# A change to a kernel

A Trainium2 kernel in raw Bass. Each change is traced through the code before it is run; then its result is given, and at the end why.

## The inputs

From the reference program:

~~~python
kernel_name = 'mk_xattn_ffn_d4_seqx_r8_1cff67'
~~~

The reference program's inputs, by name, type and shape:

~~~text
x: float32 [2, 256, 512]
ctx_4096: float32 [2, 512, 512]
mask_BxSxS2_ff0: float32 [2, 256, 512]
mask_SxS2_bk0: bool [256, 512]
L0_xattn_wq: float32 [512, 4096]
L0_xattn_wk: float32 [512, 1024]
L0_xattn_wv: float32 [512, 1024]
L0_xattn_wo: float32 [4096, 512]
L0_ffn_w12: float32 [1024, 512]
L0_ffn_b12: float32 [1024]
L0_ffn_w3: float32 [512, 512]
L0_ffn_b3: float32 [512]
L1_xattn_Wq: float32 [1536, 512]
L1_xattn_Wk: float32 [384, 512]
L1_xattn_Wv: float32 [384, 512]
L1_xattn_Wo: float32 [512, 1536]
L1_ffn_W_base: float32 [512, 512]
L1_ffn_b_base: float32 [512]
L1_ffn_W_router: float32 [8, 512]
L1_ffn_b_router: float32 [8]
L1_ffn_lora_A: float32 [8, 512, 16]
L1_ffn_lora_B: float32 [8, 16, 512]
L2_xattn_Wq: float32 [512, 4096]
L2_xattn_Wk: float32 [512, 512]
L2_xattn_Wv: float32 [512, 512]
L2_xattn_Wo: float32 [4096, 512]
L2_ffn_A: float32 [64, 16, 512]
L2_ffn_B: float32 [64, 512, 16]
L2_ffn_Wr: float32 [64, 512]
L3_xattn_w_q: float32 [512, 512]
L3_xattn_w_k: float32 [128, 512]
L3_xattn_w_v: float32 [128, 512]
L3_xattn_w_out: float32 [512, 512]
L3_ffn_W1: float32 [2048, 512]
L3_ffn_b1: float32 [2048]
L3_ffn_W2: float32 [512, 2048]
L3_ffn_b2: float32 [512]
~~~

## The kernel

This version passes the check below. Parts that the changes do not touch are left out, as marked.

~~~python
from contextlib import ExitStack
import numpy as np
import concourse.bass as bass
from concourse import mybir
ALU = mybir.AluOpType
ACT = mybir.ActivationFunctionType
AX = mybir.AxisListType
F32 = mybir.dt.float32
F32R = mybir.dt.float32r
BF16 = mybir.dt.bfloat16
U8 = mybir.dt.uint8
P = 128
B, SQ, SK, D = 2, 256, 512, 512
T = B * SQ
C = B * SK
DK = D // P
TT = T // P
HG = 4
NEG = -3.0e38
F32_MAX = 3.4028234663852886e38
# ... lines 21 to 26 stand in the diff
        self.self_keys = self_keys
        self.keys = SK + (SQ if self_keys else 0)
        self.kt = self.keys // P
        self.parts = 3 if self_keys else 2
        self.kv_tiles = 3 * self.parts
# ... lines 32 to 43 stand in the diff
def program(nc, A, out):
    ctx = ExitStack()
    with ctx:
        base = nc.sbuf_base
        base = base() if callable(base) else base
        base = (base + 31) // 32 * 32
        def at(name, shape, dt, kb):
            return nc.alloc_sbuf_tensor_at(name, shape, dt, offset=base + int(kb * KB))
        def sem(name):
            return ctx.enter_context(nc.semaphore(name))
        x = at("x", [P, TT, D], F32, 0)
        xn = at("xn", [P, TT, D], F32, 8)
        xT = [at("xT_hi", [P, DK, T], F32R, 16), at("xT_lo", [P, DK, T], F32R, 24)]
        cT = [at("cT_hi", [P, DK, C], F32R, 32), at("cT_lo", [P, DK, C], F32R, 48)]
        W = {"q": [at("wq_hi", [P, 4, 512], F32R, 64), at("wq_lo", [P, 4, 512], F32R, 72)],
             "o": [at("wo_hi", [P, 4, 512], F32R, 80), at("wo_lo", [P, 4, 512], F32R, 88)],
             "kv": [at("wkv_hi", [P, 4, 256], F32R, 96), at("wkv_lo", [P, 4, 256], F32R, 100)]}
        raw_big = at("raw_big", [P, 4, 512], F32, 104)
        raw_kv = at("raw_kv", [P, 4, 256], F32, 112)
        RAW = {"q": raw_big, "o": raw_big, "kv": raw_kv}
        ident = at("ident", [P, P], F32, 116)
        st = at("st", [P, TT, 6], F32, 116.5)
        mv = at("mv", [P, TT, 2], F32, 116.625)
        veps = at("veps", [P, TT], F32, 116.6875)
        rstd = at("rstd", [P, TT], F32, 116.71875)
        mhalf = at("mhalf", [P, TT], F32, 116.75)
        one = at("one", [P, 1], F32, 117)
        nmax = at("nmax", [P, TILES], F32, 116.8125)
        rsum = at("rsum", [P, TILES], F32, 116.875)
        rinv = at("rinv", [P, TILES], F32, 116.9375)
        R0 = 117.5
        craw = at("craw", [P, DK, C], F32, R0)
        class Space:
            pass
        def attention_space(l):
            s = Space()
            o = R0
            def take(name, shape, dt):
                nonlocal o
                size = int(np.prod(shape[1:])) * 4
                a = at(f"{l.name}_{name}", shape, dt, o)
                o += size / KB
                return a
            s.q = [take("q_hi", [P, HG, T], F32R), take("q_lo", [P, HG, T], F32R)]
            s.k = [take("k_hi", [P, B, l.keys], F32R), take("k_lo", [P, B, l.keys], F32R)]
# ... lines 89 to 97 stand in the diff
        SP = {l.name: attention_space(l) for l in (L0, L1, L2)}
        l3x = at("l3_x", [P, 4, T], F32R, R0)
        l3v = at("l3_v", [P, C // P, 4, 2, 16], F32R, R0 + 8)
        l3pt = [[at(f"l3_pt{i}_{n}", [P, 4, SQ], F32R, R0 + 12 + 8 * i + 4 * j) for j, n in enumerate(("hi", "lo"))]
                for i in range(2)]
        l3p = at("l3_p", [P, 4, SK], F32, R0 + 28)
        l3mask = at("l3_mask", [P, 2, SK], F32, R0 + 36)
        l3m8 = at("l3_m8", [P, 2, SK], U8, R0 + 40)
        l3sel = at("l3_sel", [P, 2], F32, R0 + 41)
        l3ot = [at(f"l3_ot_{n}", [P, 4, T], F32R, R0 + 42 + 8 * j) for j, n in enumerate(("hi", "lo"))]
        l3y = [[at(f"l3_y{g}_{n}", [P, C], F32R, R0 + 58 + 8 * g + 4 * j) for j, n in enumerate(("hi", "lo"))]
               for g in range(4)]
        l3t = at("l3_t", [P, 2, 512], F32R, 8)
        l3k = at("l3_k", [P, 2, 512], F32, 12)
        f_rowb = at("f_rowb", [P, 512], F32, R0)
        f0_b12 = at("f0_b12", [P, 8], F32, R0 + 2)
        f0_nb = at("f0_nb", [P, 8], F32, R0 + 2.25)
        f0_e = at("f0_e", [P, 2, 512], F32, R0 + 3)
        f0_s = at("f0_s", [P, 512], F32, R0 + 7)
        f0_g = at("f0_g", [P, 512], F32, R0 + 9)
        f_h = [at("f_h_hi", [P, 4, T], F32R, R0 + 11), at("f_h_lo", [P, 4, T], F32R, R0 + 19)]
        f1_br = at("f1_br", [P, 8], F32, R0 + 2)
        f1_z = at("f1_z", [P, TT, 8], F32, R0 + 3)
        f1_zs = at("f1_zs", [P, TT, 8], F32, R0 + 3.25)
        f1_c = at("f1_c", [P, TT, 8], F32, R0 + 3.5)
        f1_tau = at("f1_tau", [P, TT], F32, R0 + 3.75)
        f1_w = at("f1_w", [P, TT, 8], F32, R0 + 4)
        f1_h = at("f1_h", [P, TT, P], F32, R0 + 5)
        f1_ht = [at("f1_ht_hi", [P, T], F32R, R0 + 7), at("f1_ht_lo", [P, T], F32R, R0 + 9)]
        f2_s = at("f2_s", [P, TT, 64], F32, R0)
        f2_a = at("f2_a", [P, TT, 64], F32, R0 + 1)
        f2_b = at("f2_b", [P, TT, 64], F32, R0 + 2)
        f2_g = at("f2_g", [P, TT, 64], F32, R0 + 3)
        f2_m = at("f2_m", [P, TT, 2, 8], F32, R0 + 4)
        f2_nm = at("f2_nm", [P, TT], F32, R0 + 4.25)
        f2_sum = at("f2_sum", [P, TT], F32, R0 + 4.5)
        f2_r = at("f2_r", [P, TT], F32, R0 + 4.75)
        f2_tok = at("f2_tok", [P, 2, TT, 512], F32, R0 + 5)
        f2_h = [[at(f"f2_h{c}_{n}", [P, 4, T], F32R, R0 + 21 + 16 * c + 8 * j) for j, n in enumerate(("hi", "lo"))]
# ... lines 137 to 167 left out
        ps_s = [ctx.enter_context(nc.psum_tensor(f"ps_s{i}", [P, 2, 512], F32)) for i in range(2)]
        ps_t = [ctx.enter_context(nc.psum_tensor(f"ps_t{i}", [P, 512], F32)) for i in range(3)]
        ps_o = ctx.enter_context(nc.psum_tensor("ps_o", [P, 512], F32))
        ring = [ps_s[0][:, 0, :], ps_s[0][:, 1, :], ps_s[1][:, 0, :], ps_s[1][:, 1, :]]
# ... lines 172 to 183 left out
        g_full = sem("gemm_tile_full")
# ... lines 185 to 194 left out
        s_T = sem("probs_turned")
# ... lines 196 to 205 left out
        class Start:
            def __init__(self, g, hi, tile, piece, unit, q, kv, o, ra):
                self.g, self.hi, self.tile, self.piece, self.unit = g, hi, tile, piece, unit
                self.q, self.kv, self.o, self.ra = q, kv, o, ra
        counts = {n: 0 for n in ("g", "hi", "tile", "piece", "unit", "q", "kv", "o", "ra")}
# ... lines 211 to 215 left out
        def attention_counts(l):
            n = l.groups
            kv = n // l.kv_every
            phase(l.name, g=kv * l.kv_tiles + n * 8, hi=kv * l.kv_hi + n * HG, tile=n * TILES,
                  piece=n * TILES * len(l.pieces), unit=n * UNITS, q=n, kv=kv, o=n,
                  ra=n * (HG + 2) if l.rope else 0)
# ... lines 222 to 243 left out
        def load(sp, role, n, src, before, parts=P, cols=512, tiles=4):
            if before is not None:
                sp.wait_ge(w_rdy[before[0]], before[1] * 8)
            sp.dma_start(RAW[role][0:parts, 0:tiles, 0:cols], src).then_inc(w_in[role], 16)
        def split(pool, role, n, used, piece, parts=P, cols=512):
            if piece == 0:
                pool.wait_ge(w_in[role], n * 16 + 16)
                if used is not None:
                    pool.wait_ge(g_full, used)
            w = RAW[role][0:parts, piece, 0:cols]
            hi = W[role][0][0:parts, piece, 0:cols]
            lo = W[role][1][0:parts, piece, 0:cols]
            pool.tensor_tensor(hi, w, one[0:parts, 0:1].to_broadcast([parts, cols]), ALU.mult).then_inc(w_rdy[role], 1)
            pool.wait_ge(w_rdy[role], n * 8 + (2 * piece + 1))
            pool.tensor_tensor(lo, w, hi.bitcast(F32), ALU.subtract).then_inc(w_rdy[role], 1)
        def split_all(pool, role, n, used, parts=P, cols=512):
            for piece in range(4):
                split(pool, role, n, used, piece, parts, cols)
        class Norm:
            def __init__(self, i):
                self.i, self.c = i, START[f"ln{i}"]
            def dve(self, e, link):
# ... lines 266 to 275 left out
                if self.i:
                    e.wait_ge(g_full, self.c.g)
# ... lines 278 to 289 left out
        def turn_pe(e, src, g):
            for d in range(4):
                if g + d > 3:
                    e.wait_ge(g_free, g + d - 3)
                for t in range(TT):
                    mm = e.transpose(ring[(g + d) % 4][:, t * P:(t + 1) * P], src[:, t, d * P:(d + 1) * P], ident[:, :])
                mm.then_inc(g_full, 1)
        def hi_act(e, dst, src, g, scale=1.0):
            e.wait_ge(g_full, g + 1)
            e.activation(dst, src, ACT.Copy, scale=scale).then_inc(g_hi, 1)
        def lo_dve(e, dst, hi, src, hin, scale=1.0):
            e.wait_ge(g_hi, hin + 1)
            if scale == 1.0:
                e.tensor_tensor(dst, src, hi.bitcast(F32), ALU.subtract).then_inc(g_free, 1)
                return
            e.scalar_tensor_tensor(out=dst, in0=src, scalar=scale, in1=hi.bitcast(F32),
# ... lines 306 to 312 left out
        class Attention:
# ... lines 314 to 364 left out
            def pe(self, e):
                l, c, sp = self.l, self.c, self.s
                hd = l.hd
                def body(e, it, last):
# ... lines 369 to 371 left out
                    for s in range(self.per):
# ... lines 373 to 376 left out
                        for hh in range(HG):
# ... lines 378 to 381 left out
                            mm.then_inc(g_full, 1)
                            n += 1
                        if s == 0:
                            e.wait_ge(w_rdy["kv"], it * 8 + (8 * c.kv + 8))
                            for w in (0, hd):
                                for src, lo in [(cT, b * SK) for b in range(B)] + ([(xT, 0)] if l.self_keys else []):
                                    o = bank(n, q0)
                                    for d in range(DK):
                                        mm = passes(e, o[0:hd, :], planes(W["kv"], slice(None), d, slice(w, w + hd)),
                                                    planes(src, slice(None), d, slice(lo, lo + 512)), d == 0, d == DK - 1)
                                    mm.then_inc(g_full, 1)
                                    n += 1
                        def turn_values(j):
                            e.wait_ge(g_free, q0 + (HG + l.parts + j + 1))
                            for t in range(4):
                                mm = e.transpose(ps_t[j][:, t * P:t * P + hd], xn[0:hd, j, t * P:(t + 1) * P],
                                                 ident[0:hd, 0:hd])
                            mm.then_inc(g_full, 1)
                        def scores(i):
                            u, qt = i // 2, i % 2
                            b, hh = u // HG, u % HG
                            if i < 2:
                                out = HG + 2 * l.parts if s == 0 else HG
                                if l.rope:
                                    out = HG + l.parts + i
                                e.wait_ge(g_free, q0 + out)
                            else:
                                e.wait_ge(s_exp, g * TILES + (c.tile + i - 1))
                            q = planes(sp.q, slice(0, hd), hh, slice(b * SQ + qt * P, b * SQ + (qt + 1) * P))
                            for j, (lo, w) in enumerate([(0, SK)] + ([(SK, SQ)] if l.self_keys else [])):
                                mm = passes(e, ps_s[i % 2][:, j, 0:w], q,
                                            planes(sp.k, slice(0, hd), b, slice(lo, lo + w)), True, True)
                            mm.then_inc(s_S, 1)
                        def turn(i):
                            e.wait_ge(s_scl[i % 2], g * (TILES // 2) + (c.tile // 2 + i // 2 + 1))
                            for j, (k0, nk) in enumerate(l.pieces):
                                p = i * len(l.pieces) + j
                                if i == 0 and j == 0 and s == 0:
                                    e.wait_ge(g_free, o0)
                                if p >= 3:
# ... lines 422 to 428 stand in the diff
                            np_ = len(l.pieces)
                            e.wait_ge(s_tlo, g * (TILES * np_) + (c.piece + (2 * u + 2) * np_))
                            if u >= (2 if l.rope else 1):
                                e.wait_ge(s_olo, g * UNITS + (c.unit + u - (1 if l.rope else 0)))
                            for k in range(l.kt):
                                mm = passes(e, out_of(l, u)[0:hd, :], planes(sp.v, slice(None), b, k, slice(0, hd)),
                                            planes(sp.pt[u % 2], slice(None), k, slice(None)), k == 0, k == l.kt - 1)
                            mm.then_inc(s_pv, 1)
                        def project(t):
                            for hh in range(HG):
                                if t == 0 and hh == 0:
                                    e.wait_ge(w_rdy["o"], g * 8 + (8 * c.o + 8))
                                    e.wait_ge(s_olo, g * UNITS + (c.unit + HG))
                                    e.wait_ge(s_exp, g * TILES + (c.tile + TILES - 1))
                                if t == 2 and hh == 0:
                                    e.wait_ge(s_olo, g * UNITS + (c.unit + UNITS - 1))
                                if t == 2 and hh == HG - 1:
                                    e.wait_ge(s_olo, g * UNITS + (c.unit + UNITS))
# ... lines 447 to 465 stand in the diff
                        project(3)
                self.loop(e, body)
            def act(self, e):
                l, c, sp = self.l, self.c, self.s
                hd = l.hd
                def body(e, it, last):
                    def swap(r, g, ra):
                        e.wait_ge(g_full, g + (r + 1))
                        if r >= 2:
                            e.wait_ge(s_ra, ra + (r - 1))
                        for p0, p1 in ((0, 64), (64, 0)):
                            e.activation(sp.rb[p0:p0 + 64, r % 2, :], ring[r % 4][p1:p1 + 64, :], ACT.Copy)\
                                .then_inc(s_swap, 1)
                    for s in range(self.per):
                        g = self.grp(it, s)
                        q0 = self.q_start(it, s)
                        if l.rope:
                            ra0 = it * (HG + 2) + c.ra
                            swap(0, q0, ra0)
                            for r, dst in enumerate(rotated_tiles(sp, 0)):
                                if r + 1 < HG + B:
                                    swap(r + 1, q0, ra0)
                                e.wait_ge(s_ra, ra0 + (r + 1))
                                e.activation(dst, sp.ra[:, r % 2, :], ACT.Copy, scale=l.scale if r < HG else 1.0)\
                                    .then_inc(g_hi, 1)
                        else:
                            for hh in range(HG):
                                hi_act(e, sp.q[0][0:hd, hh, :], ring[hh][0:hd, :], q0 + hh, l.scale)
                            if s == 0:
# ... lines 495 to 513 stand in the diff
                                        e.wait_ge(s_pv, g * UNITS + (c.unit + u - 1))
                                for m, (k0, nk) in enumerate(l.pieces):
                                    p = j * np_ + m
                                    e.wait_ge(s_T, g * (TILES * np_) + (c.piece + p + 1))
                                    e.activation(sp.pt[u % 2][0][:, k0:k0 + nk, qt * P:(qt + 1) * P],
                                                 ps_t[p % 3][:, 0:nk * P].rearrange("p (k q) -> p k q", q=P),
                                                 ACT.Copy).then_inc(s_thi, 1)
                            if s == 0 and i < 2:
                                for j in ((0,), range(1, l.parts))[i]:
# ... lines 523 to 530 stand in the diff
            def dve(self, e, link):
                l, c, sp = self.l, self.c, self.s
                hd = l.hd
                def body(e, it, last):
                    def rotate(r, g, ra):
                        b2 = B if r < HG else 1
                        def v3(a):
                            return a.rearrange("p (b t) -> p b t", b=b2)
                        def tab(t):
                            a = t[:, 0:512 // b2]
                            return a.rearrange("p (b t) -> p b t", b=1) if b2 == 1 else \
                                a.unsqueeze(1).to_broadcast([P, b2, SQ])
                        if r >= 2:
                            e.wait_ge(g_free, g + (r - 1))
                        e.wait_ge(s_swap, ra * 2 + (2 * r + 2))
                        ra_, rb_ = v3(sp.ra[:, r % 2, :]), v3(sp.rb[:, r % 2, :])
                        e.tensor_tensor(ra_, v3(ring[r % 4]), tab(sp.cos), ALU.mult).then_inc(s_rot, 1)
                        e.tensor_tensor(rb_, rb_, tab(sp.sin), ALU.mult).then_inc(s_rot, 1)
                        e.wait_ge(s_rot, ra * 2 + (2 * r + 2))
                        e.tensor_tensor(sp.ra[:, r % 2, :], sp.ra[:, r % 2, :], sp.rb[:, r % 2, :], ALU.add).then_inc(s_ra, 1)
                    np_ = len(l.pieces)
                    for s in range(self.per):
                        g = self.grp(it, s)
                        q0, o0 = self.q_start(it, s), self.o_start(it, s)
                        h0 = self.hi_start(it, s)
                        if l.rope:
                            ra0 = it * (HG + 2) + c.ra
                            rotate(0, q0, ra0)
                            for r, (dst, hi) in enumerate(zip(rotated_tiles(sp, 1), rotated_tiles(sp, 0))):
                                if r + 1 < HG + B:
                                    rotate(r + 1, q0, ra0)
                                e.wait_ge(s_ra, ra0 + (r + 1))
                                lo_dve(e, dst, hi, sp.ra[:, r % 2, :], h0 + r, l.scale if r < HG else 1.0)
                        else:
                            for hh in range(HG):
                                lo_dve(e, sp.q[1][0:hd, hh, :], sp.q[0][0:hd, hh, :], ring[hh][0:hd, :], h0 + hh, l.scale)
                            if s == 0:
                                for n, ((dst, src), (hi, _)) in enumerate(zip(k_tiles(l, sp, 1), k_tiles(l, sp, 0)), HG):
                                    lo_dve(e, dst, hi, src, h0 + n)
                        if s == 0:
                            for j in range(l.parts):
# ... lines 572 to 583 stand in the diff
                                e.tensor_tensor(ot[1], out_of(l, u)[0:hd, :], ot[0].bitcast(F32), ALU.subtract).then_inc(s_olo, 1)
                            if i < TILES:
# ... lines 586 to 595 stand in the diff
                                else:
                                    e.tensor_reduce(nmax[:, i:i + 1], ps_flat(i)[:, 0:l.keys], AX.X, ALU.max,
# ... lines 598 to 611 stand in the diff
                                    e.wait_ge(s_thi, g * (TILES * np_) + (c.piece + p + 1))
                                    pt = [a[:, k0:k0 + nk, qt * P:(qt + 1) * P] for a in sp.pt[u % 2]]
                                    e.tensor_tensor(pt[1], ps_t[p % 3][:, 0:nk * P].rearrange("p (k q) -> p k q", q=P),
                                                    pt[0].bitcast(F32), ALU.subtract).then_inc(s_tlo, 1)
                        for t in range(TT):
                            e.wait_ge(g_full, o0 + (t + 1))
                            e.wait_ge(g_free, o0)
                            e.tensor_tensor(x[:, t, :], ring[t], x[:, t, :], ALU.add).then_inc(g_free, 1)
                self.loop(e, body)
        def out_of(l, u):
            return ps_s[1][:, 1, 0:SQ] if l.rope and u % 2 else ps_o[:, 0:SQ]
        def ps_flat(i):
            return ps_s[i % 2][:, :, :].rearrange("p a n -> p (a n)")
        def rotated_tiles(sp, plane):
            return [sp.q[plane][:, hh, :] for hh in range(HG)] + [sp.k[plane][:, b, :] for b in range(B)]
        def k_tiles(l, sp, plane):
            hd = l.hd
            out_ = [(sp.k[plane][0:hd, b, 0:SK], ring[(HG + b) % 4][0:hd, :]) for b in range(B)]
            return out_ + [(sp.k[plane][0:hd, :, SK:l.keys],
                            ring[(HG + 2) % 4][0:hd, :].rearrange("p (b t) -> p b t", b=B))]
        def v_tile(l, sp, plane, j):
            hd = l.hd
            if j < B:
                return sp.v[plane][:, j, 0:4, 0:hd], ps_t[j][:, :].rearrange("p (t d) -> p t d", d=P)[:, :, 0:hd]
            return (sp.v[plane][:, :, 4:6, 0:hd],
                    ps_t[j][:, :].rearrange("p (b t d) -> p b t d", b=B, d=P)[:, :, :, 0:hd])
        def ring_of(n, c):
            return ring[(c.g + n) % 4]
        def take_bank(e, n, c):
            if c.g + n > 3:
                e.wait_ge(g_free, c.g + n - 3)
            return ring_of(n, c)
        def token_gemm(e, n, c, a, b, kts, width=512):
            for t in range(TT):
                o = take_bank(e, n + t, c)
                for k in kts:
                    mm = passes(e, o[:, 0:width], a(k, t), b(k), k == kts[0], k == kts[-1])
                mm.then_inc(g_full, 1)
        def add_to_x(e, n, c):
            for t in range(TT):
                e.wait_ge(g_full, c.g + n + t + 1)
# ... lines 653 to 661 left out
        def f0_sp(e):
            load(e, "q", c0.q, A["f0_w12"][0], ("o", c0.o))
            e.wait_ge(g_full, c0.g - 4)
# ... lines 665 to 673 left out
        def f0_pe(e):
            for j in range(4):
                for role in ("q", "o"):
# ... lines 677 to 682 left out
                    mm.then_inc(g_full, 1)
# ... lines 684 to 687 left out
        def f0_act(e):
            for j in range(4):
                e.wait_ge(g_full, c0.g + 2 * j + 1)
# ... lines 691 to 693 left out
                e.activation(f0_e[:, j % 2, :], ring_of(2 * j, c0), ACT.Exp, bias=f0_nb[:, j:j + 1],
# ... lines 695 to 697 left out
        def f0_dve(e, link):
            e.wait_ge(s_lay, LAY["f0"])
            e.tensor_scalar(f0_nb[:, :], f0_b12[:, :], -1.0, None, ALU.mult).then_inc(s_f0s, 1)
            for j in range(4):
# ... lines 702 to 706 left out
                e.wait_ge(g_full, c0.g + 2 * j + 2)
# ... lines 708 to 716 left out
        def f1_sp(e):
            load(e, "kv", c1.kv, A["f1_wa"], ("kv", c1.kv), cols=136)
            load(e, "q", c1.q, A["f1_wb"], ("o", c1.o))
            e.wait_ge(g_full, c1.g - 4)
# ... lines 721 to 729 left out
        def f1_pe(e):
# ... lines 731 to 736 left out
            for t in range(TT):
                mm = e.transpose(o[:, t * P:(t + 1) * P], f1_h[:, t, :], ident[:, :])
            mm.then_inc(g_full, 1)
            e.wait_ge(g_free, c1.g + 9)
            e.wait_ge(w_rdy["o"], 8 * (c1.o + 1))
            for t in range(TT):
# ... lines 743 to 745 left out
                mm.then_inc(g_full, 1)
        def f1_act(e):
            hi_act(e, f1_ht[0][:, :], ring_of(8, c1), c1.g + 8)
        def f1_dve(e, link):
            e.wait_ge(s_lay, LAY["f1"])
            for t in range(TT):
                e.wait_ge(g_full, c1.g + t + 1)
# ... lines 753 to 788 left out
        def f2_pe(e):
# ... lines 790 to 795 left out
            mm.then_inc(g_full, 1)
# ... lines 797 to 807 left out
        def f2_act(e):
            for t in range(TT):
                e.wait_ge(s_f2m, 1)
                e.activation(f2_g[:, t, :], f2_s[:, t, :], ACT.Exp, bias=f2_nm[:, t:t + 1]).then_inc(s_f2e, 1)
            for half in range(2):
                turn_act(e, c2.g + 9 + 4 * half, c2.hi + 4 * half, f2_h[half])
        def f2_dve(e, link):
            e.wait_ge(g_full, c2.g + 1)
            e.tensor_copy(f2_s[:, :, :].rearrange("p t k -> p (t k)"), ring_of(0, c2)[:, 0:256]).then_inc(g_free, 1)
            e.wait_ge(g_free, c2.g + 1)
            for src, k, dst in ((f2_s, 0, f2_a), (f2_a, 1, f2_b)):
                for t in range(TT):
                    last = e.max(f2_m[:, t, k, :], src[:, t, :])
                link(last)
                for t in range(TT):
                    last = e.match_replace(dst[:, t, :], f2_m[:, t, k, :], src[:, t, :], -F32_MAX)
# ... lines 824 to 833 left out
            for half in range(2):
                for t in range(TT):
                    n = 1 + 4 * half + t
                    e.wait_ge(g_full, c2.g + n + 1)
# ... lines 838 to 847 left out
        def l3_sp(e):
            load(e, "kv", c3.kv, A["l3_wkv"][0], ("kv", c3.kv), cols=192)
            load(e, "q", c3.q, A["l3_wq"][0], ("o", c3.o))
            e.wait_ge(g_full, c3.g - 4)
# ... lines 852 to 860 left out
        def l3_pool(e):
# ... lines 862 to 866 left out
            for G in range(2):
                if G == 1:
                    split_all(e, "o", c3.o + 1, c3.g + L3_G)
                for i in range(L3_TILES):
                    e.wait_ge(s3["rec"], G * L3_TILES + i + 1)
                    e.tensor_tensor(l3p[:, i % 4, :], l3p[:, i % 4, :], rinv[:, i % TILES:i % TILES + 1].to_broadcast([P, SK]),
# ... lines 873 to 877 left out
        def l3_out(u):
            return ps_s[0][:, 1, 0:SQ] if u % 2 else ps_o[:, 0:SQ]
        def l3_pe(e):
            for G in range(2):
                n = L3_G * G
                e.wait_ge(w_rdy["kv"], 8 * (c3.kv + G + 1))
                for lo, hi in ((0, P), (P, 192)):
                    for b in range(B):
                        o = take_bank(e, n, c3)
                        for d in range(DK):
                            mm = passes(e, o[0:hi - lo, :], planes(W["kv"], slice(None), d, slice(lo, hi)),
                                        planes(cT, slice(None), d, slice(b * SK, (b + 1) * SK)), d == 0, d == DK - 1)
                        mm.then_inc(g_full, 1)
                        n += 1
                for b in range(B):
                    o = take_bank(e, n, c3)
                    e.wait_ge(g_free, c3.g + n - 1)
                    for t in range(4):
                        mm = e.transpose(o[:, t * 64:(t + 1) * 64], l3k[0:64, b, t * P:(t + 1) * P], ident[0:64, 0:64])
                    mm.then_inc(g_full, 1)
                    n += 1
                e.wait_ge(w_rdy["q"], 8 * (c3.q + G + 1))
                for m in range(4):
# ... lines 901 to 904 left out
                    mm.then_inc(g_full, 1)
                    n += 1
                e.wait_ge(g_free, c3.g + n)
                k0, u0 = G * L3_TILES, G * L3_UNITS
                for i in range(L3_PIPE):
                    if i < L3_TILES:
                        m, g, b, qt = l3_tile(i)
                        if i >= 2:
                            e.wait_ge(s3["max"], k0 + i - 1)
                        for y in range(2):
                            mm = e.matmul(ps_s[i % 2][:, 0, :], l3x[:, m, b * SQ + qt * P:b * SQ + (qt + 1) * P],
                                          l3y[g][y][:, b * SK:(b + 1) * SK], start=y == 0, stop=y == 1)
                        mm.then_inc(s3["S"], 1)
                    j = i - 3
                    if 0 <= j < L3_TILES:
                        e.wait_ge(s3["scl"], k0 + j + 1)
                        if k0 + j >= 3:
                            e.wait_ge(s3["tlo"], k0 + j - 2)
                        for k in range(4):
                            mm = e.transpose(ps_t[j % 3][:, k * P:(k + 1) * P], l3p[:, j % 4, k * P:(k + 1) * P], ident[:, :])
                        mm.then_inc(s3["T"], 1)
                    if i >= 5 and i % 2 == 1:
                        u = (i - 5) // 2
                        b = u % B
                        e.wait_ge(s3["tlo"], k0 + 2 * u + 2)
# ... lines 930 to 943 left out
        def l3_act(e):
            e.wait_ge(s3["zero"], 8)
            for G in range(2):
                n = c3.g + L3_G * G
                for b in range(B):
                    e.wait_ge(g_full, n + b + 1)
                    for g in range(4):
                        last = e.activation(l3y[g][0][32 * g:32 * g + 32, b * SK:(b + 1) * SK],
# ... lines 952 to 954 left out
                for b in range(B):
# ... lines 956 to 962 left out
                k0, u0 = G * L3_TILES, G * L3_UNITS
                for i in range(L3_PIPE + 1):
                    if i >= 6 and i % 2 == 0:
                        u = (i - 6) // 2
                        g = u // B % 4
# ... lines 968 to 970 left out
                    if 0 <= j < L3_TILES:
                        u = j // 2
                        e.wait_ge(s3["T"], k0 + j + 1)
# ... lines 974 to 977 left out
                    if i < L3_TILES:
                        c = i % TILES
                        e.wait_ge(s3["max"], k0 + i + 1)
                        e.activation(l3p[:, i % 4, :], l3p[:, i % 4, :], ACT.Exp, bias=nmax[:, c:c + 1], scale=-1.0,
                                     accum_out=rsum[:, c:c + 1]).then_inc(s3["exp"], 1)
        def l3_dve(e, link):
# ... lines 984 to 986 left out
            for G in range(2):
                n = L3_G * G
                h0 = c3.hi + 8 * G
                for b in range(B):
                    e.wait_ge(g_hi, h0 + b + 1)
                    for g in range(4):
                        y = [a[32 * g:32 * g + 32, b * SK:(b + 1) * SK] for a in l3y[g]]
# ... lines 994 to 996 left out
                for b in range(B):
                    e.wait_ge(g_full, c3.g + n + b + 1)
                    e.tensor_copy(l3k[0:64, b, :], ring_of(n + b, c3)[0:64, :]).then_inc(g_free, 1)
                n += 2
                for b in range(B):
# ... lines 1002 to 1012 left out
                k0, u0 = G * L3_TILES, G * L3_UNITS
                for i in range(L3_PIPE + 1):
                    if i < L3_TILES:
                        m, g, b, qt = l3_tile(i)
                        c = i % TILES
                        e.wait_ge(s3["S"], k0 + i + 1)
                        if k0 + i >= 4:
                            e.wait_ge(s3["T"], k0 + i - 3)
                        e.tensor_tensor_reduce(out=l3p[:, i % 4, :], in0=ps_s[i % 2][:, 0, :], in1=l3mask[:, qt, :],
                                               scale=-1.0, scalar=F32_MAX, op0=ALU.add, op1=ALU.min,
                                               accum_out=nmax[:, c:c + 1]).then_inc(s3["max"], 1)
                    j = i - 1
                    if 0 <= j < L3_TILES:
                        c = j % TILES
                        e.wait_ge(s3["exp"], k0 + j + 1)
                        if k0 + j >= TILES:
                            e.wait_ge(s3["scl"], k0 + j + 1 - TILES)
                        e.reciprocal(rinv[:, c:c + 1], rsum[:, c:c + 1]).then_inc(s3["rec"], 1)
                    if i >= 6 and i % 2 == 0:
                        u = (i - 6) // 2
                        g = u // B % 4
# ... lines 1034 to 1037 left out
                    if 0 <= j < L3_TILES:
                        pt = [a[:, :, j % 2 * P:(j % 2 + 1) * P] for a in l3pt[j // 2 % 2]]
                        e.wait_ge(s3["thi"], k0 + j + 1)
# ... lines 1041 to 1048 left out
        def f3_sp(e):
# ... lines 1050 to 1053 left out
            def load_chunk(cc):
                role = "qo"[cc % 2]
                src = A["f3_w1"][cc] if cc < 4 else A["f3_w2"][cc - 4]
                before = ("o", cf.o + cc // 2) if role == "q" else ("q", cf.q + cc // 2 + 1)
                load(e, role, (cf.q if role == "q" else cf.o) + cc // 2, src, before)
            e.wait_ge(g_full, c3.g + L3_G + 4)
# ... lines 1060 to 1062 left out
            e.wait_ge(g_full, cf.g - 4)
            e.dma_start(q_b2[:, :], A["f3_b2"]).then_inc(s_lay, 16)
            load_chunk(1)
            e.wait_ge(g_full, cf.g)
# ... lines 1067 to 1087 left out
        def f3_pe(e):
# ... lines 1089 to 1104 left out
            def turn_largest(which):
# ... lines 1106 to 1109 left out
                for t in range(TT):
                    mm = e.transpose(scale_bank[0][:, t * P:(t + 1) * P], q_amx[:, t * P:(t + 1) * P], ident[:, :])
# ... lines 1112 to 1167 left out
        def f3_act(e):
            e.wait_ge(s_lay, LAY["f3"])
            for cc in range(8):
                for j in (2 * cc, 2 * cc + 1):
                    e.wait_ge(s4["out_full"], j + 1)
                    e.activation(h[:, j, :], ring[j % 2], ACT.Identity, bias=q_b1[:, j:j + 1]).then_inc(s4["out_kept"], 1)
# ... lines 1174 to 1176 left out
                e.activation(q_int[cc % 2][:, :], q_nat[cc % 2][:, :], ACT.Copy, bias=-MAGIC).then_inc(s4["rows_int"], 1)
                for part in range(2):
                    n = 2 * cc + part
                    e.wait_ge(s4["turned"], n + 1)
                    src = ps_t[n % 2][:, :].bitcast(BF16).rearrange("p (k w) -> p k w", k=2 if cc < 4 else 8)
                    dst = q_w1[:, 2 * part:2 * part + 2, cc * 512:(cc + 1) * 512] if cc < 4 else \
                        q_w2[:, 8 * part:8 * part + 8, (cc - 4) * P:(cc - 3) * P]
                    e.activation(dst, src, ACT.Copy).then_inc(s4["turned_out"], 1)
# ... lines 1185 to 1197 left out
        def f3_dve(e, link):
            e.memset(ones[:, :], 1.0)
            link(e.tensor_copy(identb[:, :], ident[:, :]))
# ... lines 1201 to 1220 left out
            def make_diag(scales):
                for t in range(4):
                    last = e.tensor_scalar(diag4[:, t, :], ident[:, :], scales[:, t:t + 1], None, ALU.mult)
# ... lines 1224 to 1236 left out
            def quantise(dst, src, keep, i, done):
                t = q_t[:, i % 2, :]
                link(e.scalar_tensor_tensor(out=t, in0=src, scalar=keep, in1=q_rrow[:, :], op0=ALU.mult, op1=ALU.mult))
# ... lines 1240 to 1287 left out
                outlier_lo(hb)
            link(e.memset(q_amx[:, :], 0.0))
            for j in range(HT):
                e.wait_ge(s4["magnitude"], j + 1)
                e.tensor_tensor(q_amx[:, :], q_ab[:, j % 4, :], q_amx[:, :], ALU.max).then_inc(s4["magnitude_used"], 1)
                e.wait_ge(s4["magnitude_used"], j + 1)
            e.wait_ge(s4["row_full"], 3)
            e.tensor_copy(q_s2row[:, :], scale_bank[1]).then_inc(s4["row_out"], 1)
            outlier_lo(8)
            outlier_lo(9)
            token_scales(3)
            outlier_lo(10)
            outlier_lo(11)
            scale_rows(4)
            for hb in range(HT):
                quantise(hq[:, hb, :], h[:, hb, :], q_mi[:, hb:hb + 1], hb, s4["h_int"])
                if 12 + hb < HT:
                    outlier_lo(12 + hb)
            e.wait_ge(s_lay, LAY["f3"])
            add_row(e, q_b2[:, :], link)
            e.wait_ge(s4["used"], HT)
            for t in range(TT):
                last = e.tensor_tensor(x[:, t, :], ring[t], x[:, t, :], ALU.add)
            link(last)
            for t in range(TT):
                e.wait_ge(s4["acc"], t + 1)
                link(e.scalar_tensor_tensor(out=q_t[:, t % 2, :], in0=acc_i[t], scalar=q_ts[:, t:t + 1], in1=q_s2row[:, :],
                                            op0=ALU.mult, op1=ALU.mult))
                e.tensor_tensor(x[:, t, :], x[:, t, :], q_t[:, t % 2, :], ALU.add).then_inc(s4["finished"], 1)
        norms = [Norm(i) for i in range(8)]
        a0 = Attention(L0, A, None)
        a1 = Attention(L1, A, ("q", START["l1"].q))
        a2 = Attention(L2, A, ("o", START["l2"].o))
        LAY = {"l0": 16 * 3, "f0": 16 * 5, "f1": 16 * 7, "l3": 16 * 9, "f3": 16 * 11}
        block = ctx.enter_context(nc.Block())
        @block.sync
        def _(e):
            e.dma_start(x[:, :, :], A["x"]).then_inc(s_x, 16)
            e.dma_start(ident[:, :], A["ident"]).then_inc(s_const, 16)
# ... lines 1327 to 1332 stand in the diff
            a0.sp(e)
            f0_sp(e)
            a1.sp_first(e)
            a1.sp(e)
            f1_sp(e)
            a2.sp_first(e)
            a2.sp(e)
            f2_sp(e)
            l3_sp(e)
            f3_sp(e)
        @block.gpsimd
        def _(e):
            e.memset(mhalf[:, :], -0.5).then_inc(s_plink, 1)
            e.memset(one[:, :], 1.0).then_inc(s_plink, 1)
            e.wait_ge(s_plink, 2)
            a0.pool_first(e)
            norms[0].pool(e)
            a0.pool(e)
            f0_pool_first(e)
            norms[1].pool(e)
            f0_pool(e)
            a1.pool_first(e)
            norms[2].pool(e)
            a1.pool(e)
            f1_pool_first(e)
            norms[3].pool(e)
            f1_pool(e)
            a2.pool_first(e)
            norms[4].pool(e)
            a2.pool(e)
            f2_pool_first(e)
            norms[5].pool(e)
            f2_pool(e)
            l3_pool_first(e)
            norms[6].pool(e)
            l3_pool(e)
            norms[7].pool(e)
            f3_pool(e)
        @block.tensor
# ... lines 1372 to 1447 left out
def _layout(i):
# ... lines 1449 to 1457 left out
    a = {"x": i["x"].reshape(4, 128, 512).transpose(1, 0, 2),
         "ctxT": k_tiles(i["ctx_4096"].reshape(1024, 512).T),
         "ident": np.eye(128, dtype=np.float32),
# ... lines 1461 to 1463 left out
    a["cos"] = np.concatenate([np.cos(ang), np.cos(ang)]).astype(np.float32)
    a["sin"] = np.concatenate([-np.sin(ang), np.sin(ang)]).astype(np.float32)
# ... lines 1466 to 1504 left out
def kernel(**inputs):
# ... lines 1506 to 1512 left out
    A = {k[3:]: nc.dram_tensor(k, v.shape, _mybir.dt.from_np(v.dtype), kind="ExternalInput").ap() for k, v in arrays.items()}
# ... lines 1514 to 1517 left out
~~~

## The check

Each version is built for the chip and then run in the instruction-level simulator with its race detector on. The run must end, and the outputs must be finite and agree with the reference within bounds. A version can fail by a data race, a semaphore race, a deadlock, NaN or inf, wrong values, a read of memory that it has not written, or a refusal by the build. The simulator fills memory that was never written with NaN and refuses most reads of bytes that still belong to an earlier tile. The race detector takes semaphore waits and drains, with what follows from them, as order. Queue order serves between TensorE's matmuls and transposes, except in the row-tile case below; on another engine it does not order a compute instruction's write after an earlier compute instruction's read, whatever the distance. It also counts as data races, when nothing orders them, two engines on one PSUM bank and 32-partition quadrant, reads included; two matmuls from different row tiles of one tiling mode into one bank and quadrant; and two Pool instructions in which different Q7 cores both read or both write the same 16 partitions, the cores being counted from each operand's start partition. A wait on an engine's compute instruction covers its earlier compute instructions. Most reads of SBUF or PSUM bytes last written under another tensor's name are refused, padding included.

## Change 1, to the kernel above

~~~diff
--- before.py
+++ after.py
@@ -21,6 +21,8 @@
 MAGIC = 12582912.0
 FFN_H = 2048
 KB = 1024
+TILES = 2 * B * HG
+UNITS = B * HG
 class Layer:
     def __init__(self, name, groups, hd, self_keys, kv_every, rope):
         self.name, self.groups, self.hd, self.kv_every, self.rope = name, groups, hd, kv_every, rope
@@ -32,12 +34,12 @@
         self.kv_hi = 2 * self.parts
         self.pieces = [(0, 4), (4, 2)] if self_keys else [(0, 4)]
         self.scale = float(hd) ** -0.5
+        self.lag = 3 if rope else 2
+        self.slots = self.lag + 1
+        self.pipe = TILES + self.lag + 1
 L0 = Layer("l0", 8, 128, False, 1, True)
 L1 = Layer("l1", 4, 96, True, 1, False)
 L2 = Layer("l2", 8, 128, True, 2, False)
-TILES = 2 * B * HG
-UNITS = B * HG
-PIPE = TILES + 4
 L3_TILES = 4 * 16
 L3_UNITS = L3_TILES // 2
 L3_PIPE = L3_TILES + 5
@@ -89,9 +91,9 @@
             s.v = [take("v_hi", [P, B, l.kt, P], F32R), take("v_lo", [P, B, l.kt, P], F32R)]
             s.pt = [[take(f"pt{i}_{n}", [P, l.kt, SQ], F32R) for n in ("hi", "lo")] for i in range(2)]
             s.ot = [take("ot_hi", [P, HG, T], F32R), take("ot_lo", [P, HG, T], F32R)]
-            s.p = take("p", [P, 3, l.keys], F32)
+            s.p = take("p", [P, l.slots, l.keys], F32)
             if l.rope:
-                s.cos, s.sin = take("cos", [P, SK], F32), take("sin", [P, SK], F32)
+                s.cos, s.sin = at("cos", [P, SK], F32, 12), at("sin", [P, SK], F32, 14)
                 s.ra, s.rb = take("ra", [P, 2, 512], F32), take("rb", [P, 2, 512], F32)
                 s.mask = take("mask", [P, TT, SK], F32)
             return s
@@ -422,7 +424,7 @@
                                     e.wait_ge(s_tlo, g * (TILES * len(l.pieces)) + (c.piece + p - 2))
                                 for k in range(nk):
                                     mm = e.transpose(ps_t[p % 3][:, k * P:(k + 1) * P],
-                                                     sp.p[:, i % 3, (k0 + k) * P:(k0 + k + 1) * P], ident[:, :])
+                                                     sp.p[:, i % l.slots, (k0 + k) * P:(k0 + k + 1) * P], ident[:, :])
                                 mm.then_inc(s_T, 1)
                         def attend(u):
                             b = u // HG
@@ -447,19 +449,20 @@
                                 mm = passes(e, ring[t], planes(sp.ot, slice(0, hd), hh, slice(t * P, (t + 1) * P)),
                                             planes(W["o"], slice(0, hd), hh, slice(None)), hh == 0, hh == HG - 1)
                             mm.then_inc(g_full, 1)
-                        for i in range(PIPE):
+                        for i in range(l.pipe):
                             if i < TILES:
                                 scores(i)
                             if s == 0 and i < 2:
                                 for j in ((0,), range(1, l.parts))[i]:
                                     turn_values(j)
-                            if 0 <= i - 2 < TILES:
-                                turn(i - 2)
-                            if i == TILES + 1:
+                            if 0 <= i - l.lag < TILES:
+                                turn(i - l.lag)
+                            if i == TILES + l.lag - 1:
                                 project(1)
-                            if i >= 4 and i % 2 == 0 and (i - 4) // 2 < UNITS:
-                                attend((i - 4) // 2)
-                            if i == TILES:
+                            j = i - l.lag - 2
+                            if j >= 0 and j % 2 == 0:
+                                attend(j // 2)
+                            if i == TILES + l.lag - 2:
                                 project(0)
                         e.wait_ge(s_exp, g * TILES + (c.tile + TILES))
                         project(2)
@@ -495,19 +498,20 @@
                                 for n, (dst, src) in enumerate(k_tiles(l, sp, 0), HG):
                                     hi_act(e, dst, src, q0 + n)
                         np_ = len(l.pieces)
-                        for i in range(PIPE):
-                            if i >= 5 and i % 2 == 1 and (i - 5) // 2 < UNITS:
-                                u = (i - 5) // 2
+                        for i in range(l.pipe + 1):
+                            j = i - l.lag - 3
+                            if j >= 0 and j % 2 == 0:
+                                u = j // 2
                                 b, hh = u // HG, u % HG
                                 e.wait_ge(s_pv, g * UNITS + (c.unit + u + 1))
                                 e.activation(sp.ot[0][0:hd, hh, b * SQ:(b + 1) * SQ], out_of(l, u)[0:hd, :],
                                              ACT.Copy).then_inc(s_ohi, 1)
                             if i % 2 == 1 and i - 1 < TILES:
                                 e.wait_ge(s_rec, g * TILES + (c.tile + i))
-                                pr = sp.p[:, (i - 1) % 3, :]
+                                pr = sp.p[:, (i - 1) % l.slots, :]
                                 e.activation(pr, pr, ACT.Copy, scale=rinv[:, i - 1:i]).then_inc(s_scl[0], 1)
-                            if 0 <= i - 2 < TILES:
-                                j = i - 2
+                            if 0 <= i - l.lag < TILES:
+                                j = i - l.lag
                                 u, qt = j // 2, j % 2
                                 if qt == 0:
                                     if u >= 2:
@@ -523,8 +527,8 @@
                                     hi_act(e, *v_tile(l, sp, 0, j), q0 + (HG + 2 * l.parts + j))
                             if i < TILES:
                                 e.wait_ge(s_max, g * TILES + (c.tile + i + 1))
-                                src = sp.p[:, i % 3, :] if l.rope else ps_flat(i)[:, 0:l.keys]
-                                e.activation(sp.p[:, i % 3, :], src, ACT.Exp, bias=nmax[:, i:i + 1],
+                                src = sp.p[:, i % l.slots, :] if l.rope else ps_flat(i)[:, 0:l.keys]
+                                e.activation(sp.p[:, i % l.slots, :], src, ACT.Exp, bias=nmax[:, i:i + 1],
                                              scale=-1.0 if l.rope else 1.0,
                                              accum_out=rsum[:, i:i + 1]).then_inc(s_exp, 1)
                 self.loop(e, body)
@@ -572,12 +576,13 @@
                                 n = HG + l.parts + j
                                 e.wait_ge(g_full, q0 + (n + 1))
                                 e.tensor_copy(xn[0:hd, j, :], ring[n % 4][0:hd, :]).then_inc(g_free, 1)
-                        for i in range(PIPE):
+                        for i in range(l.pipe):
                             if 0 <= i - 1 < TILES:
                                 e.wait_ge(s_exp, g * TILES + (c.tile + i))
                                 e.reciprocal(rinv[:, i - 1:i], rsum[:, i - 1:i]).then_inc(s_rec, 1)
-                            if i >= 5 and i % 2 == 1 and (i - 5) // 2 < UNITS:
-                                u = (i - 5) // 2
+                            j = i - l.lag - 3
+                            if j >= 0 and j % 2 == 0:
+                                u = j // 2
                                 b, hh = u // HG, u % HG
                                 e.wait_ge(s_ohi, g * UNITS + (c.unit + u + 1))
                                 ot = [a[0:hd, hh, b * SQ:(b + 1) * SQ] for a in sp.ot]
@@ -586,10 +591,10 @@
                                 b, qt = i // (2 * HG), i % 2
                                 e.wait_ge(s_S, g * TILES + (c.tile + i + 1))
                                 if l.rope:
-                                    if i >= 3:
-                                        e.wait_ge(s_T, g * TILES + (c.piece + i - 2))
+                                    if i >= l.slots:
+                                        e.wait_ge(s_T, g * TILES + (c.piece + i - l.slots + 1))
                                     e.sem_inc(s_go, 1)
-                                    e.tensor_tensor_reduce(out=sp.p[:, i % 3, :], in0=ps_s[i % 2][:, 0, :],
+                                    e.tensor_tensor_reduce(out=sp.p[:, i % l.slots, :], in0=ps_s[i % 2][:, 0, :],
                                                            in1=sp.mask[:, 2 * b + qt, :], scale=-1.0, scalar=F32_MAX,
                                                            op0=ALU.add, op1=ALU.min,
                                                            accum_out=nmax[:, i:i + 1]).then_inc(s_max, 1)
@@ -598,14 +603,14 @@
                                                     negate=True).then_inc(s_max, 1)
                             if i % 2 == 0 and 0 <= i - 1 < TILES:
                                 e.wait_ge(s_rec, g * TILES + (c.tile + i))
-                                pr = sp.p[:, (i - 1) % 3, :]
+                                pr = sp.p[:, (i - 1) % l.slots, :]
                                 e.tensor_scalar(pr, pr, rinv[:, i - 1:i], None, ALU.mult).then_inc(s_scl[1], 1)
                             if s == 0 and i < 2:
                                 for j in ((0,), range(1, l.parts))[i]:
                                     dst, src = v_tile(l, sp, 1, j)
                                     lo_dve(e, dst, v_tile(l, sp, 0, j)[0], src, h0 + (HG + l.parts + j))
-                            if 0 <= i - 2 < TILES:
-                                j = i - 2
+                            if 0 <= i - l.lag < TILES:
+                                j = i - l.lag
                                 u, qt = j // 2, j % 2
                                 for m, (k0, nk) in enumerate(l.pieces):
                                     p = j * np_ + m
@@ -1327,6 +1332,7 @@
             e.dma_start(craw[:, :, :], A["ctxT"]).then_inc(s_ctx, 16)
             a0.sp_first(e)
             e.wait_ge(s_csplit, 8)
+            e.wait_ge(g_full, 4)
             e.dma_start(SP["l0"].cos[:, :], A["cos"]).then_inc(s_lay, 16)
             e.dma_start(SP["l0"].sin[:, :], A["sin"]).then_inc(s_lay, 16)
             e.dma_start(SP["l0"].mask[:, :, :], A["l0_mask"]).then_inc(s_lay, 16)
~~~

### Trace

1. The diff, hunk by hunk.
   - Constants: `TILES` = 16 and `UNITS` = 8 move up. `PIPE` = 20 is removed.
   - Layer: `lag`, `slots`, `pipe` are added. Only L0 passes `rope=True`, so L0 has lag 3, slots 4, pipe 20, while L1 and L2 have lag 2, slots 3, pipe 19.
   - Space: `s.p` takes `l.slots` slots. `cos` and `sin` move to 12 and 14 KiB, inside `xn` (8 to 16).
   - PE: `turn`, `attend` and `project` positions; the slot index in `turn`.
   - ACT: `range(l.pipe + 1)`, the unit index of `s_ohi`, slot indices, lag.
   - DVE: `range(l.pipe)`, the unit index of `s_olo`, the `s_T` wait, slot indices, lag.
   - SP: a new `e.wait_ge(g_full, 4)` before the `cos`, `sin` and `mask` loads.

2. Space. L0 took 6 KiB for `p` plus 4 KiB for the tables; it now takes 8 KiB for `p`. The region shrinks by 2 KiB. L1 and L2 keep 3 slots. No growth, so no refusal from this.

3. `cos` and `sin` over `xn`. They cover `xn[:, 2]` and `xn[:, 3]`. Do the loads meet a reader of `xn`? `turn_pe` reads all four token tiles for each d and increments `g_full` once per d, so `g_full >= 4` means all 16 transposes of the first norm have completed, and their source writes before them. The values turned in L0 use `xn[0:hd, j, :]` for `j in range(l.parts)`, with parts 2: bytes 8 to 12 KiB. That misses the tables. L2 has three parts and would touch 12 KiB, but has no rope and reads no table. The readers in `rotate` use the same names that the DMAs wrote. Whether the new wait blocks SP forever: the turns need norm 0 and `ident`, which were issued before it. This closes.

4. Slots of `p` in L0. DVE writes tile i to slot i % 4. At i = 4 it waits `s_T >= c.piece + 1`, so the transposes of tile 0 are finished. At i = 15 it waits for 12, covering tile 11, the prior user of slot 3. L0 has one piece per tile, so `c.piece + i - l.slots + 1` counts tiles. ACT exponentiates after `s_max`, the scaling waits `s_rec`, and `turn` waits `s_scl`. For a new group, the first four tiles carry no `s_T` wait, but the previous group's low-plane work on DVE waited for `s_thi`, which follows `s_T` up to 16. Ordered.

5. PE schedule, L0, i = 0..19. `turn(i - 3)` runs at i = 3..18, giving all 16 tiles. `attend` has j = i - 5: i = 5 gives u = 0, i = 11 gives u = 3, i = 19 gives u = 7. All eight units run. `project(0)` comes at i = 17, `project(1)` at 18, and `project(2)`, `project(3)` after the loop. For L1, j = i - 4 reaches 14 at i = 18, so u = 7 is also reached.

6. ACT schedule, L0, i = 0..20. j = i - 6: i = 6 gives u = 0, i = 12 gives u = 3, i = 20 gives u = 7. The extra trip of `l.pipe + 1` is what reaches u = 7. `s_ohi` gets eight increments per group. For L1, i = 0..19, j = i - 5, u = 7 at i = 19.

7. DVE schedule, L0. The loop is `for i in range(l.pipe)`, so i = 0..19, with `j = i - l.lag - 3` = i - 6. i = 6 gives u = 0, i = 12 gives u = 3, i = 18 gives j = 12 and u = 6. i = 19 gives j = 13, odd, so nothing. u = 7 needs i = 20, which this loop does not have. Is u = 7 served elsewhere? The printed statement with `.then_inc(s_olo, 1)` stands only inside this branch, and after the loop comes `for t in range(TT)` with the additions to x. The old loop ran to i = 19 and used (i - 5) // 2, which did reach 7. So DVE now raises `s_olo` seven times in the group. L1 loses the same unit: i stops at 18 while u = 7 needs 19.

8. Who waits for the eighth? In `project`, t = 2 and hh = 0 waits `s_olo >= g * UNITS + (c.unit + UNITS - 1)`, that is 7 for group 0 with `c.unit` 0. This is met by u = 6. At hh = 3 it waits `c.unit + UNITS` = 8. With seven increments this never holds. PE stops there and never issues the last product of `project(2)`, so its `g_full` increment is missing.

9. Could some other engine supply the increment later? DVE leaves its loop, waits `g_full >= o0 + 1` and `o0 + 2`, met by `project(0)` and `project(1)`, and then waits `o0 + 3`, which is the increment PE is withholding. The next group's `s_olo` increments come only after this on the DVE queue. PE waits on DVE and DVE waits on PE.

10. Does something stop earlier in group 0? `attend(7)` at PE i = 19 waits `s_olo >= 6`, supplied by u = 5 at DVE i = 16, and `s_tlo >= 16`, supplied at DVE i = 18. `project(0)` waits `s_olo >= 4` (u = 3, DVE i = 12) and `s_exp >= 15`, which ACT reaches at i = 14. ACT i = 20 waits `s_pv >= 8` from `attend(7)`. No earlier cycle appears.

11. Banks before the stop. `project(0)` and `project(1)` write `ring[0]` and `ring[1]`, both in `ps_s[0]`. The last tile there is 14, released by `s_exp >= 15`. `project(2)` writes `ring[2]` after all 16 exps. The odd output bank `ps_s[1][:, 1]` is `ring[3]`, untouched until `project(3)`, which is not reached. The Trainium skill asks for semaphore guarding by bank and quadrant, and these waits give it.

12. Weighing. The slot reuse and the table move close by printed waits. The short DVE loop is independent of timing: in the first group of L0, PE waits for `s_olo` 8 while only 7 can arrive, and DVE waits for `g_full` `o0 + 3`. The forecast is a hang in the first attention group, with no earlier fault found in the printed lines.

Verdict before the run: it deadlocks (chance of passing: 2 in 100).

### Result

The version deadlocked.

~~~text
DeadlockException: Deadlock detected!
simulate(): machine quiescent with 38 timeline(s) still parked — deadlock:
  core 0 I-10192: parked on SemWait { wait: SyncWait { sync_type: semaphore, id: 116, ant_name: Some("gemm_tile_full"), wait_mode: sem_ge_reg, wait_value: None, wait_reg: Some("Activation_tmp_10189") }, receive_overhead_ns: 8 }
  core 0 I-13302: parked on SemWait { wait: SyncWait { sync_type: semaphore, id: 116, ant_name: Some("gemm_tile_full"), wait_mode: sem_ge_reg, wait_value: None, wait_reg: Some("DVE_tmp_13299") }, receive_overhead_ns: 11 }
  core 0 I-17255: parked on SemWait { wait: SyncWait { sync_type: semaphore, id: 115, ant_name: Some("w_o_split"), wait_mode: sem_ge_reg, wait_value: None, wait_reg: Some("SP_tmp_222") }, receive_overhead_ns: 0 }
  core 0 I-2107: parked on SemWait { wait: SyncWait { sync_type: semaphore, id: 133, ant_name: Some("attention_out_lo"), wait_mode: sem_ge_reg, wait_value: None, wait_reg: Some("PE_tmp_1608") }, receive_overhead_ns: 29 }
[cut]
~~~

## Trying a fix

Steps 7 to 9 found this fault. In the message, `I-2107` is PE parked on `attention_out_lo`, and `I-13302` is DVE parked on `gemm_tile_full`. The repair must give DVE the trip for unit 7 before its additions to `x`, as ACT already has.

~~~diff
--- before.py
+++ after.py
@@ -577,5 +577,5 @@
                                 e.wait_ge(g_full, q0 + (n + 1))
                                 e.tensor_copy(xn[0:hd, j, :], ring[n % 4][0:hd, :]).then_inc(g_free, 1)
-                        for i in range(l.pipe):
+                        for i in range(l.pipe + 1):
                             if 0 <= i - 1 < TILES:
                                 e.wait_ge(s_exp, g * TILES + (c.tile + i))
~~~

DVE now reaches i = 20 in L0 and i = 19 in L1 and L2, so `s_olo` gets eight increments per group. Every other branch is false on that trip. Its wait for `s_ohi` is served by ACT after `attend(7)`, which needs at most `s_olo` 7, so no cycle forms. The remaining risk is a later fault hidden by the hang, likely at the tables inside `xn` when left-out norm lines rewrite it; that risk looks small. Chance of passing: 88 in 100.

The patched version passed the check.

The pass confirms that the one added DVE trip lets the whole check finish, and that the feared second fault at the tables inside `xn` did not show; the patched version was not run on a chip. The patch cures the fault and gives up no part of the change: slots, lags and tables stay. DVE could also serve unit 7 after its loop, before the additions to `x`.

## Why change 1 failed

The deciding rule comes from the code: a wait needs increments that add up to the value it names. The old DVE loop ran to `i` = 19, where `(i - 5) // 2` gave unit 7; the changed loop also ends at 19 in L0, but its new index reaches unit 7 only at `i` = 20. The Trainium skill's page on debugging hangs lists unsatisfiable semaphore waits as a cause, so a chip would hang too (not run).

The trace in hindsight. The forecast was right. Step 7 decided it by running the DVE loop to its last trip, and steps 8 and 9 closed the cycle. Step 10's values 6, 16, 4 and 15 also hold. Step 11 is wrong that `ring[3]` is untouched until `project(3)`: in L0 `attend` writes the odd units there, and what guards `project(3)` is the wait in `project(2)` for the eighth `s_olo`, which follows the last read of unit 7. Step 3 rests partly on left-out norm lines, and step 8 takes `c.unit` as 0 from a left-out start. The patched version keeps the four slots, the `s_T` wait and the tables inside `xn` and passes, which settles steps 3 and 4 for the checker.

To carry over. When a software-pipelined loop's lag or length changes, compute for each engine the trip that serves the last unit and compare it with that engine's own range. Count the increments against the largest value another engine waits for.
